# Third landing buffer for the value-stage inputs, zero-fill moved to the vector engine, tensor-engine warm-up and earlier first products, reordered vector tail

A Trainium2 kernel in raw Bass for eight cores, reviewed for correctness before it was run.

## The reference

~~~python
import numpy as np
import jax
import jax.numpy as jnp
def _softmax(x, axis=-1):
    return jax.nn.softmax(x, axis=axis)
def _gelu(x):
    return jax.nn.gelu(x, approximate=True)
def _silu(x):
    return jax.nn.silu(x)
def _sigmoid(x):
    return jax.nn.sigmoid(x)
def _layernorm(x, axis=-1, eps=1e-5):
    m = jnp.mean(x, axis=axis, keepdims=True)
    v = jnp.var(x, axis=axis, keepdims=True)
    return (x - m) / jnp.sqrt(v + eps)
def _scatter_add(tgt, idx, src, axis=0):
    return tgt.at[idx].add(src)
def _segment_sum(src, seg, n):
    return jax.ops.segment_sum(src, seg, n)
kernel_name = 'mk_seq_postln_d1_jaxref_1024_9dcb24'
def setup_inputs(seed: int = 0):
    np.random.seed(seed)
    _w = jnp.asarray
    def _L0_attn_setup():
        import jax, jax.numpy as jnp
        import numpy as np
        B, S, D = (4, 2048, 1024)
        key = jax.random.key(seed)
        k1, k2 = jax.random.split(key)
        x = jax.random.normal(k1, (B, S, D), dtype=jnp.float32)
        W = jax.random.normal(k2, (2 * D, D), dtype=jnp.float32) * 0.02
        return {'x': x, 'W': W}
    _L0_attn_in = _L0_attn_setup()
    def _L0_ffn_setup():
        import jax, jax.numpy as jnp
        import numpy as np
        DIM = 1024
        def _reference_tuple_inner(x, W_r, W_k, W_v, mu_r, mu_k):
            B, T, C = x.shape
            x_prev = jnp.concatenate([jnp.zeros((B, 1, C), x.dtype), x[:, :-1, :]], axis=1)
            xr = mu_r * x + (1.0 - mu_r) * x_prev
            xk = mu_k * x + (1.0 - mu_k) * x_prev
            r = jax.nn.sigmoid(jnp.einsum('btc,dc->btd', xr, W_r))
            k = jnp.einsum('btc,dc->btd', xk, W_k)
            k_act = jnp.square(jax.nn.relu(k))
            out = r * jnp.einsum('btc,dc->btd', k_act, W_v)
            new_state = x[:, -1, :]
            return (out, new_state)
        key = jax.random.key(seed)
        ks = jax.random.split(key, 6)
        B, T, C = (8, 2048, DIM)
        x = jax.random.normal(ks[0], (B, T, C), dtype=jnp.float32)
        s = 1.0 / np.sqrt(C)
        W_r = jax.random.uniform(ks[1], (C, C), jnp.float32, -s, s)
        W_k = jax.random.uniform(ks[2], (C, C), jnp.float32, -s, s)
        W_v = jax.random.uniform(ks[3], (C, C), jnp.float32, -s, s)
        mu_r = jax.random.uniform(ks[4], (C,), jnp.float32)
        mu_k = jax.random.uniform(ks[5], (C,), jnp.float32)
        return {'x': x, 'W_r': W_r, 'W_k': W_k, 'W_v': W_v, 'mu_r': mu_r, 'mu_k': mu_k}
    _L0_ffn_in = _L0_ffn_setup()
    _d = {
        "L0_attn_x": _L0_attn_in["x"],
        "L0_attn_W": _L0_attn_in["W"],
        "L0_ffn_W_r": _L0_ffn_in["W_r"],
        "L0_ffn_W_k": _L0_ffn_in["W_k"],
        "L0_ffn_W_v": _L0_ffn_in["W_v"],
        "L0_ffn_mu_r": _L0_ffn_in["mu_r"],
        "L0_ffn_mu_k": _L0_ffn_in["mu_k"],
    }
    _x0 = _d["L0_attn_x"]
    _d["L0_attn_x"] = jax.random.normal(jax.random.fold_in(jax.random.key(seed), 1), (8, 2048, 1024), dtype=_x0.dtype)
    del _x0
    return _d
def reference(L0_attn_x, L0_attn_W, L0_ffn_W_r, L0_ffn_W_k, L0_ffn_W_v, L0_ffn_mu_r, L0_ffn_mu_k):
    def _L0_attn_ref(x, W):
        import jax, jax.numpy as jnp
        import numpy as np
        B, S, D = (4, 2048, 1024)
        d = x.shape[-1]
        kv = x @ W.T
        K, V = (kv[..., :d], kv[..., d:])
        n = x.shape[-2]
        causal = jnp.tril(jnp.ones((n, n), dtype=bool))
        mask = jnp.where(causal, jnp.float32(0.0), -jnp.inf).astype(x.dtype)
        scores = jnp.einsum('bqd,bkd->bqk', x, K) + mask
        attn = jax.nn.softmax(scores, axis=-1)
        return x + jnp.einsum('bqk,bkd->bqd', attn, V)
    def _L0_ffn_ref(x, W_r, W_k, W_v, mu_r, mu_k):
        import jax, jax.numpy as jnp
        import numpy as np
        DIM = 1024
        def _reference_tuple_inner(x, W_r, W_k, W_v, mu_r, mu_k):
            B, T, C = x.shape
            x_prev = jnp.concatenate([jnp.zeros((B, 1, C), x.dtype), x[:, :-1, :]], axis=1)
            xr = mu_r * x + (1.0 - mu_r) * x_prev
            xk = mu_k * x + (1.0 - mu_k) * x_prev
            r = jax.nn.sigmoid(jnp.einsum('btc,dc->btd', xr, W_r))
            k = jnp.einsum('btc,dc->btd', xk, W_k)
            k_act = jnp.square(jax.nn.relu(k))
            out = r * jnp.einsum('btc,dc->btd', k_act, W_v)
            new_state = x[:, -1, :]
            return (out, new_state)
        return _reference_tuple_inner(x, W_r, W_k, W_v, mu_r, mu_k)[0]
    x = L0_attn_x
    x = _layernorm(x + _L0_attn_ref(x, L0_attn_W), axis=-1)
    x = _layernorm(x + _L0_ffn_ref(x, L0_ffn_W_r, L0_ffn_W_k, L0_ffn_W_v, L0_ffn_mu_r, L0_ffn_mu_k), axis=-1)
    return x
~~~

## The kernel before

This version passed the check below.

Parts that the change does not touch are left out, as marked.

~~~python
import contextlib
import itertools
import numpy as np
import concourse.bass as bass
import concourse.mybir as mybir
from concourse.bass_utils import run_bass_kernel_spmd
F32 = mybir.dt.float32
BF16 = mybir.dt.bfloat16
AF = mybir.ActivationFunctionType
ALU = mybir.AluOpType
AX = mybir.AxisListType
S, D = 2048, 1024
NCH = D // 128
NQ = S // 128
EPS = 1e-5
BASE = 16_416
KB = 1024
NST = 5
NROW = 6
STG_B = 513 * 4 + 12
ORDER = [15, 3, 14, 2, 13, 1, 0, 12, 11, 10, 9, 8, 7, 6, 5, 4]
LAST = ORDER[-1]
POS = {q: p for p, q in enumerate(ORDER)}
def build_program():
    nc = bass.Bass("TRN2", target_bir_lowering=False)
    def din(name, shape):
        return nc.dram_tensor(name, shape, F32, kind="ExternalInput").ap()
# ... lines 28 to 33 left out
    y_d = nc.dram_tensor("y", [S, D], F32, kind="ExternalOutput").ap()
    x1_d = nc.dram_tensor("x1", [S, D], F32, kind="Internal").ap()
    x1t_d = nc.dram_tensor("x1t", [D, S + 128], F32, kind="Internal").ap()
    wc_d = nc.dram_tensor("wc", [3, 2, 7, 512, 512], BF16, kind="Internal").ap()
    ka_d = nc.dram_tensor("ka", [D, S], F32, kind="Internal").ap()
    r_d = nc.dram_tensor("r", [S, D], F32, kind="Internal").ap()
    def at(name, shape, dt, off):
        return nc.alloc_sbuf_tensor_at(name, shape, dt, offset=BASE + off, align_bytes=4).ap()
    def hilo(name, n, w, off):
        hi = at(name + "H", [128, n * w], BF16, off).rearrange("p (c w) -> p c w", w=w)
        lo = at(name + "L", [128, n * w], BF16, off + 2 * n * w).rearrange("p (c w) -> p c w", w=w)
        return hi, lo
    oA, oB, oC, oD, oE, oF, oG = 0, 32 * KB, 64 * KB, 96 * KB, 128 * KB, 160 * KB, 176 * KB
    oST = 192 * KB
    oX = oST + NST * STG_B
    oM = oX + 4 * KB
    K = [hilo("K0", 8, 512, oA), hilo("K1", 8, 512, oB), hilo("K2", 8, 512, oC), hilo("K3", 8, 512, oE)]
    V = [hilo("V0", 4, 1024, oA + 16 * KB), hilo("V1", 4, 1024, oB + 16 * KB),
         hilo("V2", 4, 1024, oC + 16 * KB), hilo("V3", 4, 1024, oF)]
    WK, WV = hilo("WK", 8, 1024, oD), hilo("WV", 8, 1024, oE)
    XP = [hilo("XP0", 8, 512, oF), hilo("XP1", 8, 512, oG), hilo("XP2", 8, 512, oF), hilo("XP3", 8, 512, oG)]
    XQ = [hilo("XQ0", 8, 512, oE + 16 * KB), hilo("XQ1", 8, 512, oE),
          hilo("XQ2", 8, 512, oE + 16 * KB), XP[3]]
    STG = [at(f"STG{i}", [128, 513], F32, oST + i * STG_B) for i in range(NST)]
    PROB = at("PROB", [128, 2048], F32, oD)
    PROBS = at("PROBS", [128, 512], F32, oD + 28 * KB)
    PH = [at(f"PH{i}", [128, 1024], BF16, o) for i, o in enumerate([oD + 24 * KB, oD + 26 * KB, oST + 4 * STG_B])]
    PT = [at(f"PT{i}", [128, 1024], BF16, o) for i, o in enumerate([oD + 8 * KB, oD + 10 * KB, oD + 30 * KB])]
    Z = [at(f"Z{i}", [128, 1024], F32, oD + 12 * KB + i * 4 * KB) for i in range(2)]
    XTS = [at(f"XTS{i}", [128, 512], F32, oD + 20 * KB + i * 2 * KB) for i in range(2)]
    UT = at("UT", [128, 1024], F32, oX)
    def seven(name, w, off):
        return at(name, [128, 7 * w], BF16, off).rearrange("p (m w) -> p m w", w=w)
    UNIT_AT = [oC, oC + 16 * KB, oC, oC + 16 * KB, oC, oC + 16 * KB, oG, oC + 16 * KB, oG, oF, oE + 16 * KB, oG]
    UO = {o: (seven(f"UO{o}H", 512, o), seven(f"UO{o}L", 512, o + 7 * KB)) for o in sorted(set(UNIT_AT))}
    def unit_out(u):
        return UO[UNIT_AT[u]]
    def slots(name, offs):
        return [at(f"{name}{m}", [128, 4096], BF16, o).rearrange("p (h c w) -> p h c w", h=2, w=512)
                for m, o in enumerate(offs)]
    WA = slots("WA", [oE + 16 * KB, oE + 24 * KB, oG + 8 * KB, oF + 8 * KB, oF, oC, oG])
    WB = slots("WB", [oA, oA + 8 * KB, oD + 16 * KB, oA + 24 * KB, oA + 16 * KB, oB + 24 * KB, oD + 8 * KB])
    W = [WA, WB, WA]
    AC = [[(seven(f"AC{b}{p}H", 256, o), seven(f"AC{b}{p}L", 256, o + 3584)) for p, o in enumerate(offs)]
          for b, offs in enumerate([[oD + 24 * KB, oC + 8 * KB, oC + 15 * KB, oC + 22 * KB],
                                    [oE, oE + 7 * KB, oB + 8 * KB, oB + 15 * KB]])]
    TP = [at(f"TP{i}", [128, 1024], F32, o) for i, o in enumerate([oD + 4 * KB, oB, oB + 4 * KB])]
    SU = [at(f"SU{i}", [128, 1024], F32, o) for i, o in enumerate([oX, oD])]
    SN = [at(f"SN{i}", [128, 512], F32, o) for i, o in enumerate([oE + 14 * KB, oC + 29 * KB, oD + 4 * KB])]
    OUT = [at(f"OUT{i}", [128, 512], F32, o) for i, o in enumerate([oD + 6 * KB, oB + 22 * KB, oST + 4 * STG_B])]
    RR = [at(f"RR{i}", [128, 1024], F32, oA + o * KB) for i, o in enumerate([0, 4, 24, 28, 8, 12])]
    X1 = [at(f"X1_{i}", [128, 1024], F32, o)
          for i, o in enumerate([oA + 16 * KB, oA + 20 * KB, oB + 24 * KB, oB + 28 * KB, oD + 8 * KB, oD + 12 * KB])]
    IDN = at("IDN", [128, 128], F32, oM)
    MASK = at("MASK", [128, 128], F32, oM + 512)
    MUR = at("MUR", [128, NCH], F32, oM + 1024)
    MUK = at("MUK", [128, NCH], F32, oM + 1056)
    NEGM = [at(f"NEGM{i}", [128, 1], F32, oM + 1088 + 4 * i) for i in range(3)]
    MX4 = at("MX4", [128, 4], F32, oM + 1104)
    Z4 = [at(f"Z4_{i}", [128, 4], F32, oM + (1120, 1336, 1352)[i]) for i in range(3)]
    ZC = at("ZC", [128, 1], F32, oM + 1136)
    RZ = [at(f"RZ{i}", [128, 1], F32, oM + 1140 + 4 * i) for i in range(2)]
    BN = at("BN", [128, 12], F32, oM + 1152)
    MV = [at(f"MV{i}", [128, 2], F32, oM + 1200 + 8 * i) for i in range(2)]
    VE = [at(f"VE{i}", [128, 1], F32, oM + 1216 + 4 * i) for i in range(2)]
    RS = [at(f"RS{i}", [128, 1], F32, oM + 1224 + 4 * i) for i in range(2)]
    NEGH = at("NEGH", [128, 1], F32, oM + 1232)
    CONST0 = nc.alloc_sbuf_tensor_at("CONST0", [128, 1], F32, offset=BASE + oM + 1236, align_bytes=4)
    nc.const_aps.register(F32, 0.0, CONST0.ap())
    NM = [at(f"NM{i}", [128, 1], F32, oM + 1240 + 4 * i) for i in range(2)]
    NB = [at(f"NB{i}", [128, 1], F32, oM + 1248 + 4 * i) for i in range(2)]
    SM = [at(f"SM{i}", [128, 1], F32, oM + 1256 + 4 * i) for i in range(2)]
    SQ = [at(f"SQ{i}", [128, 1], F32, oM + 1264 + 4 * i) for i in range(2)]
    MUR1 = at("MUR1", [128, NCH], F32, oM + 1272)
    MUK1 = at("MUK1", [128, NCH], F32, oM + 1304)
    ZERO = at("ZERO", [128, 512], F32, oX)
    PS = [nc.alloc_psum_tensor(f"ps{i}", [128, 512], F32).ap() for i in range(8)]
    stack = contextlib.ExitStack()
    def sem(name):
        return stack.enter_context(nc.semaphore(name))
    ld_c = sem("ld_c")
    ld_st = [sem(f"ld_st{i}") for i in range(NST)]
    ld_z, st_x1, st_xt = ([sem(f"{n}{i}") for i in range(2)] for n in ("ld_z", "st_x1", "st_xt"))
    st_zero = sem("st_zero")
    st_w = {o: sem(f"st_w{o // KB}") for o in sorted(set(UNIT_AT))}
    ld_w = [sem(f"ld_w{i}") for i in range(3)]
    ld_wg = sem("ld_wg")
    ld_t = [sem(f"ld_t{i}") for i in range(2)]
    ld_pt = [sem(f"ld_pt{i}") for i in range(3)]
    st_o = [sem(f"st_o{i}") for i in range(3)]
    ld_r, ld_x1, st_y = ([sem(f"{n}{i}") for i in range(NROW)] for n in ("ld_r", "ld_x1", "st_y"))
    pe_p, pe_s, pe_t, pe_pv = sem("pe_p"), sem("pe_s"), sem("pe_t"), sem("pe_pv")
    pe_m = {m: sem(f"pe_m{m}") for m in range(1, 8)}
    v_step, v_st, v_p, v_pt = sem("v_step"), sem("v_st"), sem("v_p"), sem("v_pt")
    v_negm, v_z, v_var, v_x1 = sem("v_negm"), sem("v_z"), sem("v_var"), sem("v_x1")
    v_ut, v_w, v_mx, v_ac = sem("v_ut"), sem("v_w"), sem("v_mx"), sem("v_ac")
    v_c = {k: sem(f"v_c{k}") for k in (11, 22, 21, 12)}
    v_u = {k: sem(f"v_u{k}") for k in (2, 3, 4)}
    v_last = sem("v_last")
    v_rm, v_y, v_init = sem("v_rm"), sem("v_y"), sem("v_init")
    a_st, a_p, a_pt, a_exp, a_xt = sem("a_st"), sem("a_p"), sem("a_pt"), sem("a_exp"), sem("a_xt")
    a_w, a_mx, a_ac, a_u1, a_y = sem("a_w"), sem("a_mx"), sem("a_ac"), sem("a_u1"), sem("a_y")
    a_re, a_ka, a_sig = sem("a_re"), sem("a_ka"), sem("a_sig")
    a_sm, a_nm, a_sq = sem("a_sm"), sem("a_nm"), sem("a_sq")
    g_rs, g_nb, g_s, g_add = sem("g_rs"), sem("g_nb"), sem("g_s"), sem("g_add")
    g_step, g_zero = sem("g_step"), sem("g_zero")
    def xs(tt, cc, x):
        return "st", x0_d[cc * 128:(cc + 1) * 128, tt * 512:(tt + 1) * 512], x[0][:, cc, :], x[1][:, cc, :]
    def ws(d, h, cc, w):
        c = slice(h * 512, (h + 1) * 512)
        return "st", d[cc * 128:(cc + 1) * 128, c], w[0][:, cc, c], w[1][:, cc, c]
    CH = []
    N = {}
    def add(name, items):
        N[name] = (len(CH), len(CH) + len(items))
        CH.extend(items)
    def unit(u):
        d, p = (fk_d, fr_d, fv_d)[u // 4], u % 4
        add(f"u{u}", [("w", d[c * 128:(c + 1) * 128, h * 512:(h + 1) * 512], u) for c in (p, p + 4) for h in range(2)])
    def mixed(x):
        tt, p = 3 - x % 16 // 4, x % 4
        add(f"m{x}", [("m", x1t_d[c * 128:(c + 1) * 128, tt * 512 + 127:tt * 512 + 640], 2 * x + e)
                      for e, c in enumerate((p + 4, p))])
    add("first", [y for cc in range(NCH) for y in (xs(0, cc, XP[0]), ws(wk_d, 0, cc, WK), ws(wk_d, 1, cc, WK))])
    add("wv", [ws(wv_d, h, cc, WV) for h in range(2) for cc in range(NCH)])
    add("x1", [xs(1, cc, XP[1]) for cc in range(NCH)])
    unit(0)
    unit(1)
    add("x2", [xs(2, cc, XP[2]) for cc in range(NCH)])
    for u in range(2, 9):
        unit(u)
    add("x3", [xs(3, cc, XP[3]) for cc in range(NCH)])
    unit(9)
    unit(10)
# ... lines 168 to 175 left out
    for n in range(len(CH)):
# ... lines 177 to 180 left out
        last[i] = n
    def landed(wait, n):
        wait(ld_st[PLACE[n]], 16 * NTH[n])
    n_plain = list(itertools.accumulate(1 if c[0] == "st" else 0 for c in CH))
    def plain(n):
# ... lines 186 to 188 left out
    CASTS = {11: N["xq1a"], 10: N["xq1b"]}
    MIXES = {ORDER[11 + x]: x for x in range(4)}
# ... lines 191 to 203 left out
    FIRST = [(15, 0), (15, 1), (15, 2), (15, 3), (3, 0)]
    SCORES = {15: [(14, 0), (14, 1)], 3: [(14, 2), (14, 3), (2, 0)], 14: [(13, 0), (13, 1)],
# ... lines 206 to 217 left out
    def there(q, g):
        if q == 0:
            return 2
        p = before(q)
        while p is not None and (G(p) <= g or (p > 3) != (q > 3)):
            p = before(p)
        return p
    def stored(wait, units):
        for u in units:
            wait(st_w[UNIT_AT[u]], 32 * UNIT_AT[:u + 1].count(UNIT_AT[u]))
    PTI, NPT, OLDPT, PHI, OLDPH, lastt, lasth = [], [], [], [], [], {}, {}
    for k in range(40):
# ... lines 230 to 236 left out
        lastt[i], lasth[j] = k, k
    def turned(wait, k):
        wait(ld_pt[PTI[k]], 16 * NPT[k])
    def at_once(q):
        return 2 if q > 7 or q < 4 else 1
    def t_x(q, i):
        return 2 * POS[q] + i
    def t_bank(q, i):
        return PS[5] if q == 15 else PS[4 + i]
    def stage(n):
        return n // 8
    def tokens(n):
        return (3 - n % 8 // 2) * 512
    PROD = {1: (2, 0), 2: (0, 1), 3: (6, 2), 4: (1, 6), 5: (3, 3), 6: (4, 4), 7: (5, 5)}
    ORDER_P = (1, 2, 6, 7, 5, 4, 3)
    QUARTERS = [(i, j, u) for u in range(2) for i, j in ((0, 0), (1, 1), (1, 0), (0, 1))]
    BANKS = (0, 1, 2, 3, 6, 7)
    BANKS8 = (4, 5, 2, 3, 6, 7, 0, 1)
    def bank(n, k):
        t = 7 * n + ORDER_P.index(k)
        return PS[BANKS[t % 6] if t < 14 else BANKS8[(t - 14) % 8]]
    def kept(wait, n):
        for i in range(3):
            wait(st_o[i], 16 * ((n - i + 2) // 3))
    def product_read(wait, n, k):
        if k == 1:
            wait(a_u1, n + 1)
        elif k in (6, 7, 5):
            wait(v_u[{6: 2, 7: 3, 5: 4}[k]], n + 1)
        else:
            wait(v_c[{2: 11, 4: 21, 3: 12}[k]], n + 1)
    def summed(g):
        return 8 * (g // 4) + (3, 4, 7, 8)[g % 4]
    def tp(x):
        return TP[0] if x < 4 else TP[1 + x % 2]
    def su(x):
        return SU[0] if x < 4 else SU[x % 2]
    def pair_free(wait, x):
        if x >= 6:
            wait(v_ac, 2 * (x - 1))
        elif x >= 4:
            wait(pe_s, 40)
        elif x > 0:
            wait(v_ac, 2 * x)
        else:
            wait(v_pt, first(8) + 3)
    def sync_program(sy):
        def store_unit(u):
            sy.wait_ge(v_w, u + 1)
            o, p = unit_out(u), u % 4
            for h in range(2):
                dst = wc_d[u // 4, h, :, p * 128:(p + 1) * 128, :].rearrange("m p w -> p m w")
                sy.dma_start(out=dst, in_=o[h]).then_inc(st_w[UNIT_AT[u]], 16)
        def load(n):
# ... lines 291 to 299 left out
            sy.dma_start(out=dst, in_=CH[n][1]).then_inc(ld_st[PLACE[n]], 16)
            if OLD[n] is not None and CH[OLD[n]][0] == "w" and OLD[n] + 1 == N[f"u{CH[OLD[n]][2]}"][1]:
                store_unit(CH[OLD[n]][2])
        def load_half(s, m, h, done):
# ... lines 304 to 306 left out
            for h in range(2):
                load_half(s, m, h, done)
        def load_unit(x):
            if x < 32:
                for n in range(*N[f"m{x}"]):
                    load(n)
                return
            pair_free(sy.wait_ge, x)
            b, p = x // 4 - 8, x % 4
            t0 = (3 - b) * 512
            for e, c in enumerate((p + 4, p)):
                sy.dma_start(out=tp(x)[:, e * 512:(e + 1) * 512],
                             in_=ka_d[c * 128:(c + 1) * 128, t0:t0 + 512]).then_inc(ld_t[x % 2], 16)
        def store_out(o):
            b, (i, j, u) = o // 8, QUARTERS[o % 8]
            t0 = tokens(2 * b) + i * 256
            if b < 4:
                sy.wait_ge(a_ka, o + 1)
                r0 = j * 512 + u * 256
                dst = ka_d[r0:r0 + 256, t0:t0 + 256].rearrange("(t p) s -> p t s", p=128)
                sy.dma_start(out=dst, in_=OUT[o % 3].rearrange("p (t s) -> p t s", s=256)).then_inc(st_o[o % 3], 16)
            else:
                sy.wait_ge(a_sig, o - 32 + 1)
                dst = r_d[t0 + u * 128:t0 + u * 128 + 128, j * 512:(j + 1) * 512]
                sy.dma_start(out=dst, in_=OUT[o % 3]).then_inc(st_o[o % 3], 16)
        def row0(g):
            n, i = 16 + g // 2, 1 - g % 2
            return tokens(n) + i * 256 + n % 2 * 128
        def load_rows(g):
            if g >= NROW:
                sy.wait_ge(st_y[g % NROW], 16 * (g // NROW))
            else:
                sy.wait_ge(pe_m[(6, 5, 4)[g // 2]], 16)
            kept(sy.wait_ge, 40 + g // 4 * 8)
            t = row0(g)
            sy.dma_start(out=RR[g % NROW], in_=r_d[t:t + 128, :]).then_inc(ld_r[g % NROW], 16)
            sy.dma_start(out=X1[g % NROW], in_=x1_d[t:t + 128, :]).then_inc(ld_x1[g % NROW], 16)
        def store_rows(g):
# ... lines 345 to 349 left out
            for h in range(2):
                c = slice(h * 512, (h + 1) * 512)
                sy.wait_ge(v_y, h + 1)
                sy.dma_start(out=y_d[t:t + 128, c], in_=X1[g % NROW][:, c]).then_inc(st_y[g % NROW], 16)
        for n in range(12):
# ... lines 355 to 371 left out
        for q in ORDER:
# ... lines 373 to 388 left out
            elif q == 9:
# ... lines 390 to 393 left out
                sy.wait_ge(st_zero, 32)
                load_unit(0)
                load_unit(1)
            elif q == 8:
                load_slot(0, 1, ld_w[0])
            elif q == 7:
                load_unit(2)
                load_slot(0, 5, ld_w[0])
            elif q == 6:
                load_unit(3)
                stored(sy.wait_ge, range(12))
                load_slot(0, 6, ld_wg)
            elif q == 5:
                load_slot(0, 2, ld_wg)
                for i in range(2):
                    sy.wait_ge(st_xt[i], 16 * (POS[7] + 1))
                load_unit(4)
        for x in (5, 6, 7):
            load_unit(x)
        for b in range(12):
            s = b // 4
            for u in range(2):
                y, t = 4 * b + 4 + 2 * u, 2 * (b - 8) + u
                def refill(y):
                    x = y + 4 if y + 4 < 32 else y + 2
                    if 32 <= x < 48 or y + 4 < 32:
                        if x == 8:
                            for i in range(2):
                                sy.wait_ge(st_xt[i], 16 * 16)
                        if x == 32:
                            kept(sy.wait_ge, 32)
                        load_unit(x)
                def store(k):
                    store_out(8 * b + k)
                    if k in (0, 2, 3, 5, 6) and b % 4 < 3:
                        i = 5 * (b % 4) + (0, 2, 3, 5, 6).index(k)
                        if i == 0 and b == 0:
                            sy.wait_ge(pe_pv, 40)
                            sy.wait_ge(pe_s, 40)
                        elif i == 0:
                            sy.wait_ge(pe_m[3], 8)
                        elif i == 10 and b == 2:
                            for j in range(2):
                                sy.wait_ge(st_x1[j], 16 * 8)
                        if i < 14:
                            load_half(s + 1, (0, 1, 4, 5, 3, 6, 2)[i // 2], i % 2, ld_w[s + 1])
                    if b == 7 and k == 5:
                        load_rows(0)
                        load_rows(1)
                if s < 2:
                    store(4 * u)
                    if y > 4:
                        refill(y)
                    store(4 * u + 1)
                    if y == 4:
                        refill(y)
                    store(4 * u + 2)
                    refill(y + 1)
                    store(4 * u + 3)
                else:
                    refill(y)
                    if t > 0:
                        store_rows(2 * t - 2)
                        store_rows(2 * t - 1)
                    else:
                        load_rows(2)
                        load_rows(3)
                    refill(y + 1)
                    if t == 0:
                        load_rows(4)
                        load_rows(5)
                    if t > 0 and 2 * t + 4 < 16:
                        load_rows(2 * t + 4)
                        load_rows(2 * t + 5)
# ... lines 468 to 471 left out
    def gpsimd_program(gp):
        done = [0]
        def step(ins):
            ins.then_inc(g_step, 1)
            done[0] += 1
            gp.wait_ge(g_step, done[0])
        def load_z(q):
            gp.dma_start(out=Z[POS[q] % 2], in_=xtok_d[q * 128:(q + 1) * 128, :]).then_inc(ld_z[POS[q] % 2], 16)
# ... lines 480 to 483 left out
                    gp.wait_ge(a_y, m - 17)
                step(gp.tensor_scalar(VE[m % 2], SQ[m % 2], 1.0 / D, EPS, op0=ALU.mult, op1=ALU.add))
            else:
                gp.wait_ge(v_var, m + 1 if m < 16 else 17)
            gp.tensor_tensor(RS[m % 2], VE[m % 2], NEGH, op=ALU.pow).then_inc(g_rs, 1)
            if 16 <= m < 31:
                gp.wait_ge(g_rs, m + 1)
                gp.tensor_tensor(NB[m % 2], NM[m % 2], RS[m % 2], op=ALU.mult).then_inc(g_nb, 1)
        def sums(x):
            if x < 32:
                gp.wait_ge(v_mx, 2 * x + 2)
            else:
                gp.wait_ge(ld_t[x % 2], 32 * ((x - 32) // 2 + 1))
            if x < 5:
                if x > 0:
                    gp.wait_ge(v_ac, 2 * x)
                else:
                    gp.wait_ge(v_w, 12)
            elif x == 5:
                gp.wait_ge(v_pt, 40)
            else:
                gp.wait_ge(v_ac, 2 * (x - 1))
            a12, a22, a11, a21 = (tp(x)[:, k * 256:(k + 1) * 256] for k in range(4))
            s1, s2, s3, s4 = (su(x)[:, k * 256:(k + 1) * 256] for k in range(4))
            step(gp.tensor_tensor(s1, a21, a22, op=ALU.add))
            gp.tensor_tensor(s3, a11, a21, op=ALU.subtract)
            step(gp.tensor_tensor(s2, s1, a11, op=ALU.subtract))
            gp.tensor_tensor(s4, a12, s2, op=ALU.subtract).then_inc(g_s, 1)
        adds = [0]
        def residual(b, k):
            i, j, u = QUARTERS[k]
            g = 4 * (b - 8) + 2 * u + 1 - i
            c = slice(j * 512, (j + 1) * 512)
            gp.wait_ge(ld_x1[g % NROW], 16 * (g // NROW + 1))
            adds[0] += 1
            gp.wait_ge(v_rm, adds[0])
            gp.tensor_tensor(X1[g % NROW][:, c], X1[g % NROW][:, c], RR[g % NROW][:, c], op=ALU.add).then_inc(g_add, 1)
        gp.wait_ge(pe_p, 8)
        gp.memset(ZERO, 0.0).then_inc(g_zero, 1)
        gp.wait_ge(g_zero, 1)
        for i in range(2):
            dst = x1t_d[i * 512:(i + 1) * 512, 0:128].rearrange("(c p) s -> p c s", p=128)
            gp.dma_start(out=dst, in_=ZERO.rearrange("p (c s) -> p c s", s=128)).then_inc(st_zero, 16)
        gp.wait_ge(v_init, 1)
        gp.wait_ge(pe_p, 64)
        load_z(ORDER[0])
        load_z(ORDER[1])
        for m, q in enumerate(ORDER):
            x = MIXES[after(q)] if after(q) in MIXES else None
            rstd(m)
            if q == LAST:
                sums(4)
# ... lines 536 to 560 left out
            if t < 7:
                residual(b, k + 2)
                residual(b, k + 3)
        rstd(30)
        rstd(31)
    def tensor_program(te):
        def triple(out, a, b, at_first, at_last):
            te.matmul(out, a[0], b[0], start=at_first, stop=False)
            te.matmul(out, a[0], b[1], start=False, stop=False)
            return te.matmul(out, a[1], b[0], start=False, stop=at_last)
        def staged(n):
            te.wait_ge(v_st, plain(n))
        for cc in range(NCH):
            staged(3 * cc + 1)
            for j in range(8):
                if j == 4:
                    staged(3 * cc + 2)
                c = slice(j * 128, (j + 1) * 128)
                mm = triple(PS[j], (WK[0][:, cc, c], WK[1][:, cc, c]),
                            (XP[0][0][:, cc, :], XP[0][1][:, cc, :]), cc == 0, cc == NCH - 1)
                if cc == NCH - 1:
                    mm.then_inc(pe_p, 1)
        for ss in range(2, 16):
            kind, h, tt = proj(ss)
            for cc in range(NCH):
                if ss < 4:
                    staged(N["wv"][0] + 8 * (ss - 2) + cc)
                elif ss % 4 == 0:
                    staged(N[f"x{tt}"][0] + cc)
                for j in range(4):
                    if cc == 0:
                        te.wait_ge(v_p, 4 * (ss - 2) + j + 1)
                    x = XP[tt]
                    if kind == "K":
                        c = slice((4 * h + j) * 128, (4 * h + j + 1) * 128)
                        a = (WK[0][:, cc, c], WK[1][:, cc, c])
                        b = (x[0][:, cc, :], x[1][:, cc, :])
                    else:
                        a = tuple(y[:, cc, j * 128:(j + 1) * 128] for y in x)
                        b = tuple(y[:, cc, h * 512:(h + 1) * 512] for y in WV)
                    mm = triple(PS[(ss % 2) * 4 + j], a, b, cc == 0, cc == NCH - 1)
                    if cc == NCH - 1:
                        mm.then_inc(pe_p, 1)
        def scores(blocks):
            for q, g in blocks:
                if (q, g) in ((11, 0), (7, 0), (3, 0)):
                    staged(N[{11: "xq2", 7: "xq1b", 3: "xq0"}[q]][1] - 1)
                x = XQ[q // 4]
                c = slice((q % 4) * 128, (q % 4 + 1) * 128)
                w, p = wid(q, g), there(q, g)
                if p is not None:
                    te.wait_ge(a_exp, first(p) + g + 1)
                elif q == 15 and g < 3:
                    te.wait_ge(v_p, 60)
                else:
# ... lines 616 to 622 left out
        def flip_x(q, i):
# ... lines 624 to 627 left out
            elif e == 1:
                te.wait_ge(a_xt, 1)
            elif q == 3 and i == 0:
                te.wait_ge(a_exp, first(2) + 1)
            elif q == 14:
# ... lines 633 to 639 left out
        def product(n, k, parts=(0, 1, 2, 3)):
# ... lines 641 to 644 left out
            if 0 in parts:
                if k == 1 and n in (0, 8, 16):
                    te.wait_ge(ld_w[s], 32 * (5 if s == 0 else 7))
                elif k == 6 and u == 0:
                    te.wait_ge(v_ac, 8 * b + 8)
                elif k == 4 and n == 0:
                    te.wait_ge(ld_wg, 32 * 2)
# ... lines 652 to 661 left out
            for t in range(2 if s == 0 else 1):
                for p in parts:
                    if k in (1, 2) and u == 0 and t == 0:
                        te.wait_ge(v_ac, 8 * b + 2 * p + 1)
                    if s == 0:
                        c = slice((2 * u + t) * 128, (2 * u + t + 1) * 128)
# ... lines 668 to 673 left out
            if 3 in parts:
                mm.then_inc(pe_m[k], 1)
        te.wait_ge(ld_c, 64)
        scores(FIRST)
# ... lines 678 to 728 left out
    def vector_program(ve):
# ... lines 730 to 736 left out
        def low_st(a, b):
            for n in range(a, b):
                _, _, hi, lo = CH[n]
                ve.wait_ge(a_st, plain(n))
                minus(lo, hi, STG[PLACE[n]][:, 0:512]).then_inc(v_st, 1)
        def low_p(ss):
            kind, h, tt = proj(ss)
            for j in range(4):
                ve.wait_ge(a_p, 4 * ss + j + 1)
                ps = PS[(ss % 2) * 4 + j]
                if kind == "K":
                    minus(K[tt][1][:, 4 * h + j, :], K[tt][0][:, 4 * h + j, :], ps).then_inc(v_p, 1)
                else:
                    c = slice(h * 512, (h + 1) * 512)
                    minus(V[tt][1][:, j, c], V[tt][0][:, j, c], ps).then_inc(v_p, 1)
        def flat(t, a, b):
# ... lines 753 to 756 left out
        def weight_1(u):
# ... lines 758 to 766 left out
            ve.tensor_tensor(UT[:, 512:1024], b22, UT[:, 0:512], op=ALU.subtract).then_inc(v_ut, 1)
            for m, f in enumerate((b11, b21, b22)):
                ve.wait_ge(a_w, 5 * u + m + 1)
                minus(ol[:, m, :], oh[:, m, :], f)
            ve.wait_ge(v_ut, 2 * u + 1)
            ve.wait_ge(a_w, 5 * u + 4)
            step(minus(flat(ol, 3, 5), flat(oh, 3, 5), UT))
        def weight_2(u):
            b11, b12, b21, b22, oh, ol = unit_parts(u)
            ve.tensor_tensor(UT[:, 0:512], b22, b12, op=ALU.subtract)
            ve.tensor_tensor(UT[:, 512:1024], b21, UT[:, 512:1024], op=ALU.subtract).then_inc(v_ut, 1)
            ve.wait_ge(v_ut, 2 * u + 2)
            ve.wait_ge(a_w, 5 * u + 5)
            minus(flat(ol, 5, 7), flat(oh, 5, 7), UT).then_inc(v_w, 1)
        def weight_unit(u):
            weight_1(u)
            weight_2(u)
        ve.memset(NEGH, -0.5)
        ve.memset(CONST0.ap(), 0.0).then_inc(v_init, 1)
        low_st(0, 34)
        low_p(0)
        low_p(1)
        low_st(34, 40)
        low_p(2)
        low_st(40, 48)
        weight_unit(0)
        low_p(3)
        weight_unit(1)
        low_p(4)
        low_st(*N["x2"])
# ... lines 797 to 867 left out
        def low_unit(x):
            hi, lo = AC[x // 4 % 2][x % 4]
            ve.wait_ge(a_ac, 2 * x + 1)
            minus(flat(lo, 0, 3), flat(hi, 0, 3), tp(x)[:, 0:768]).then_inc(v_ac, 1)
            ve.wait_ge(a_ac, 2 * x + 2)
            minus(flat(lo, 3, 7), flat(hi, 3, 7), su(x)).then_inc(v_ac, 1)
        ve.wait_ge(ld_c, 64)
        for mu, mu1 in ((MUR, MUR1), (MUK, MUK1)):
# ... lines 876 to 919 left out
        gated = [0]
        def add_up(out, a, ps, count):
            ve.tensor_tensor(out, a, ps, op=ALU.add).then_inc(count, 1)
        def u2(n):
            ve.wait_ge(pe_m[6], n + 1)
            ve.wait_ge(a_u1, n + 1)
            if n > 0:
                ve.wait_ge(v_c[12], n)
            add_up(SN[1], SN[0], bank(n, 6), v_u[2])
        def u3(n):
            ve.wait_ge(pe_m[7], n + 1)
            ve.wait_ge(v_u[2], n + 1)
            if n > 0:
# ... lines 933 to 937 left out
        def quarter(b, k):
# ... lines 939 to 945 left out
            elif o >= 67:
                ve.wait_ge(v_rm, o - 66)
            ve.wait_ge(pe_m[{11: 2, 22: 5, 21: 4, 12: 3}[c]], n + 1)
            if c == 11:
                ve.wait_ge(a_u1, n + 1)
            else:
                ve.wait_ge(v_u[{22: 3, 21: 3, 12: 4}[c]], n + 1)
            add_up(OUT[o % 3], SN[{11: 0, 22: 2, 21: 2, 12: 1}[c]], bank(n, {11: 2, 22: 5, 21: 4, 12: 3}[c]), v_c[c])
            if s == 2:
                g = 4 * (b - 8) + 2 * u + 1 - i
                rr = RR[g % NROW][:, j * 512:(j + 1) * 512]
                ve.wait_ge(ld_r[g % NROW], 16 * (g // NROW + 1))
                ve.wait_ge(v_c[c], n + 1)
                ve.tensor_tensor(rr, rr, OUT[o % 3], op=ALU.mult).then_inc(v_rm, 1)
        def early(g, j, sums):
            ve.wait_ge(ld_x1[g % NROW], 16 * (g // NROW + 1))
            c = slice(j * 512, (j + 1) * 512)
            rr, x1 = RR[g % NROW][:, c], X1[g % NROW][:, c]
            step(ve.tensor_tensor(OUT[1 + j], rr, sums, op=ALU.mult))
            step(ve.tensor_tensor(x1, x1, OUT[1 + j], op=ALU.add))
        def late(g, j, ps):
            c = slice(j * 512, (j + 1) * 512)
            rr, x1 = RR[g % NROW][:, c], X1[g % NROW][:, c]
            step(ve.tensor_tensor(OUT[1 + j], rr, ps, op=ALU.mult))
            return ve.tensor_tensor(x1, x1, OUT[1 + j], op=ALU.add)
        for b in range(12):
            for u in range(2):
# ... lines 973 to 989 left out
                if n == 23:
                    ve.wait_ge(v_u[3], 24)
                    early(14, 0, SN[2])
                    ve.wait_ge(g_add, 29)
                    ve.bn_stats(BN[:, 0:6], X1[15 % NROW][:, 0:512])
                quarter(b, k + 1)
                u4(n)
                if y < 48:
                    low_unit(y + 1)
                if n < 23:
                    quarter(b, k + 2)
                if y + 3 < 32:
                    mix(y + 3)
                if n < 23:
                    quarter(b, k + 3)
        x1 = X1[15 % NROW]
        ve.wait_ge(v_u[4], 24)
        early(15, 1, SN[1])
        ve.wait_ge(pe_m[4], 24)
        late(14, 0, bank(23, 4)).then_inc(v_last, 1)
        ve.wait_ge(pe_m[3], 24)
        step(late(15, 1, bank(23, 3)))
        step(ve.bn_stats(BN[:, 6:12], x1[:, 512:1024]))
        step(ve.bn_aggr(MV[1], BN))
        ve.wait_ge(g_rs, 30)
        ve.tensor_scalar_add(VE[1], MV[1][:, 1:2], EPS).then_inc(v_var, 1)
        ve.wait_ge(g_rs, 32)
        for h in range(2):
            part = x1[:, h * 512:(h + 1) * 512]
            ve.tensor_scalar(part, part, MV[1][:, 0:1], RS[1], op0=ALU.subtract, op1=ALU.mult).then_inc(v_y, 1)
    def scalar_program(sc):
        def high_st(a, b):
            for n in range(a, b):
                landed(sc.wait_ge, n)
                sc.copy(CH[n][2], STG[PLACE[n]][:, 0:512]).then_inc(a_st, 1)
        def high_p(ss):
            kind, h, tt = proj(ss)
            for j in range(4):
                sc.wait_ge(pe_p, 4 * ss + j + 1)
                ps = PS[(ss % 2) * 4 + j]
                if kind == "K":
                    sc.copy(K[tt][0][:, 4 * h + j, :], ps).then_inc(a_p, 1)
# ... lines 1032 to 1035 left out
        def weight_unit(u):
# ... lines 1037 to 1040 left out
            stored(sc.wait_ge, [v for v in range(u) if UNIT_AT[v] == UNIT_AT[u]][-1:])
            for m, k in enumerate((0, 2, 3)):
                landed(sc.wait_ge, n + k)
                sc.copy(oh[:, m, :], STG[PLACE[n + k]][:, 0:512]).then_inc(a_w, 1)
            for h in range(2):
                sc.wait_ge(v_ut, 2 * u + h + 1)
                sc.copy(flat(oh, 3 + 2 * h, 5 + 2 * h), UT).then_inc(a_w, 1)
        sc.wait_ge(v_init, 1)
        sc.copy(SM[0], NEGH)
        high_st(0, 34)
# ... lines 1051 to 1109 left out
        def scale(x):
            mu = MUK if x < 16 else MUR
            pair_free(sc.wait_ge, x)
            for e, n in enumerate(range(*N[f"m{x}"])):
                cc = x % 4 + 4 * (1 - e)
                landed(sc.wait_ge, n)
                sc.activation(out=tp(x)[:, e * 512:(e + 1) * 512], in_=STG[PLACE[n]][:, 1:513],
                              func=AF.Identity, scale=mu[:, cc:cc + 1]).then_inc(a_mx, 1)
        def high_pieces(x):
# ... lines 1119 to 1121 left out
                turned(sc.wait_ge, first(7) - 2)
            elif x == 1:
                sc.wait_ge(pe_pv, first(8) + 3)
            elif x == 4:
                sc.wait_ge(pe_s, 40)
            elif x == 7:
                sc.wait_ge(pe_pv, 40)
            elif b >= 2 and p == 0:
                sc.wait_ge(pe_m[3], 2 * b - 2)
            if x < 32:
                sc.wait_ge(v_mx, 2 * x + 2)
            else:
                sc.wait_ge(ld_t[x % 2], 32 * ((x - 32) // 2 + 1))
            sc.copy(flat(AC[b % 2][p][0], 0, 3), tp(x)[:, 0:768]).then_inc(a_ac, 1)
        def high_sums(x):
            sc.wait_ge(g_s, x + 1)
            sc.copy(flat(AC[x // 4 % 2][x % 4][0], 3, 7), su(x)).then_inc(a_ac, 1)
        def high_unit(x):
            high_pieces(x)
            high_sums(x)
        sc.wait_ge(ld_c, 64)
        def high_probs(q, a, b):
            for g in range(a, min(b, G(q))):
                high_p_t(q, g)
        def softmax(blocks, nxt):
            chunks = ended(blocks)
            if nxt is not None and nxt not in chunks:
                high_probs(nxt, 0, 2)
            for c in chunks:
                for g in range(G(c)):
                    expo(c, g)
                    if c == nxt and g == min(1, G(c) - 1):
                        high_probs(c, 0, at_once(c))
        softmax(FIRST, 15)
        for q in ORDER:
# ... lines 1157 to 1169 left out
            if q in MIXES:
                scale(MIXES[q])
            if G(q) > 1 and q < 15:
                rows_t(prev, 0)
                rows_t(prev, 1)
# ... lines 1175 to 1188 left out
        def copy_u1(n):
            sc.wait_ge(pe_m[1], n + 1)
            if n > 0:
                sc.wait_ge(v_u[2], n)
            sc.copy(SN[0], bank(n, 1)).then_inc(a_u1, 1)
        def finish(b, k):
            i, j, u = QUARTERS[k]
# ... lines 1196 to 1265 left out
_NC_CACHE = []
# ... lines 1267 to 1284 left out
~~~

## The change

The change gives the third product stage a third landing buffer, so the `ka` units from 38 on are fetched one unit further ahead. The zero tile is now filled by the vector engine at the very start. It serves the padding store and also feeds ten dummy matmuls that keep the tensor engine busy while the first chunks load. The first high-by-high products start as soon as the rounded halves exist, and the last rows' vector work is reordered so that row 14 is released sooner.

~~~diff
--- before.py
+++ after.py
@@ -76,9 +76,9 @@
     W = [WA, WB, WA]
     AC = [[(seven(f"AC{b}{p}H", 256, o), seven(f"AC{b}{p}L", 256, o + 3584)) for p, o in enumerate(offs)]
           for b, offs in enumerate([[oD + 24 * KB, oC + 8 * KB, oC + 15 * KB, oC + 22 * KB],
                                     [oE, oE + 7 * KB, oB + 8 * KB, oB + 15 * KB]])]
-    TP = [at(f"TP{i}", [128, 1024], F32, o) for i, o in enumerate([oD + 4 * KB, oB, oB + 4 * KB])]
+    TP = [at(f"TP{i}", [128, 1024], F32, o) for i, o in enumerate([oD + 4 * KB, oB, oB + 4 * KB, oD + 16 * KB])]
     SU = [at(f"SU{i}", [128, 1024], F32, o) for i, o in enumerate([oX, oD])]
     SN = [at(f"SN{i}", [128, 512], F32, o) for i, o in enumerate([oE + 14 * KB, oC + 29 * KB, oD + 4 * KB])]
     OUT = [at(f"OUT{i}", [128, 512], F32, o) for i, o in enumerate([oD + 6 * KB, oB + 22 * KB, oST + 4 * STG_B])]
     RR = [at(f"RR{i}", [128, 1024], F32, oA + o * KB) for i, o in enumerate([0, 4, 24, 28, 8, 12])]
@@ -117,9 +117,9 @@
     st_zero = sem("st_zero")
     st_w = {o: sem(f"st_w{o // KB}") for o in sorted(set(UNIT_AT))}
     ld_w = [sem(f"ld_w{i}") for i in range(3)]
     ld_wg = sem("ld_wg")
-    ld_t = [sem(f"ld_t{i}") for i in range(2)]
+    ld_t = [sem(f"ld_t{i}") for i in range(3)]
     ld_pt = [sem(f"ld_pt{i}") for i in range(3)]
     st_o = [sem(f"st_o{i}") for i in range(3)]
     ld_r, ld_x1, st_y = ([sem(f"{n}{i}") for i in range(NROW)] for n in ("ld_r", "ld_x1", "st_y"))
     pe_p, pe_s, pe_t, pe_pv = sem("pe_p"), sem("pe_s"), sem("pe_t"), sem("pe_pv")
@@ -129,15 +129,15 @@
     v_ut, v_w, v_mx, v_ac = sem("v_ut"), sem("v_w"), sem("v_mx"), sem("v_ac")
     v_c = {k: sem(f"v_c{k}") for k in (11, 22, 21, 12)}
     v_u = {k: sem(f"v_u{k}") for k in (2, 3, 4)}
     v_last = sem("v_last")
-    v_rm, v_y, v_init = sem("v_rm"), sem("v_y"), sem("v_init")
+    v_rm, v_y, v_init, v_zero = sem("v_rm"), sem("v_y"), sem("v_init"), sem("v_zero")
     a_st, a_p, a_pt, a_exp, a_xt = sem("a_st"), sem("a_p"), sem("a_pt"), sem("a_exp"), sem("a_xt")
     a_w, a_mx, a_ac, a_u1, a_y = sem("a_w"), sem("a_mx"), sem("a_ac"), sem("a_u1"), sem("a_y")
     a_re, a_ka, a_sig = sem("a_re"), sem("a_ka"), sem("a_sig")
     a_sm, a_nm, a_sq = sem("a_sm"), sem("a_nm"), sem("a_sq")
     g_rs, g_nb, g_s, g_add = sem("g_rs"), sem("g_nb"), sem("g_s"), sem("g_add")
-    g_step, g_zero = sem("g_step"), sem("g_zero")
+    g_step = sem("g_step")
     def xs(tt, cc, x):
         return "st", x0_d[cc * 128:(cc + 1) * 128, tt * 512:(tt + 1) * 512], x[0][:, cc, :], x[1][:, cc, :]
     def ws(d, h, cc, w):
         c = slice(h * 512, (h + 1) * 512)
@@ -266,14 +266,22 @@
         else:
             wait(v_c[{2: 11, 4: 21, 3: 12}[k]], n + 1)
     def summed(g):
         return 8 * (g // 4) + (3, 4, 7, 8)[g % 4]
+    def tp_at(x):
+        return 0 if x < 4 else 1 + x % 2 if x < 38 else (3, 1, 2)[(x - 38) % 3]
     def tp(x):
-        return TP[0] if x < 4 else TP[1 + x % 2]
+        return TP[tp_at(x)]
+    def keys_landed(wait, x):
+        wait(ld_t[tp_at(x) - 1], 32 * [tp_at(i) for i in range(32, x + 1)].count(tp_at(x)))
     def su(x):
         return SU[0] if x < 4 else SU[x % 2]
     def pair_free(wait, x):
-        if x >= 6:
+        if x >= 39:
+            wait(v_ac, 2 * (x - 2))
+        elif x == 38:
+            wait(pe_m[3], 16)
+        elif x >= 6:
             wait(v_ac, 2 * (x - 1))
         elif x >= 4:
             wait(pe_s, 40)
         elif x > 0:
@@ -315,9 +323,9 @@
             b, p = x // 4 - 8, x % 4
             t0 = (3 - b) * 512
             for e, c in enumerate((p + 4, p)):
                 sy.dma_start(out=tp(x)[:, e * 512:(e + 1) * 512],
-                             in_=ka_d[c * 128:(c + 1) * 128, t0:t0 + 512]).then_inc(ld_t[x % 2], 16)
+                             in_=ka_d[c * 128:(c + 1) * 128, t0:t0 + 512]).then_inc(ld_t[tp_at(x) - 1], 16)
         def store_out(o):
             b, (i, j, u) = o // 8, QUARTERS[o % 8]
             t0 = tokens(2 * b) + i * 256
             if b < 4:
@@ -414,9 +422,9 @@
             s = b // 4
             for u in range(2):
                 y, t = 4 * b + 4 + 2 * u, 2 * (b - 8) + u
                 def refill(y):
-                    x = y + 4 if y + 4 < 32 else y + 2
+                    x = y + 4 if y + 4 < 32 else y + 2 if y < 36 else y + 3
                     if 32 <= x < 48 or y + 4 < 32:
                         if x == 8:
                             for i in range(2):
                                 sy.wait_ge(st_xt[i], 16 * 16)
@@ -450,8 +458,10 @@
                     store(4 * u + 2)
                     refill(y + 1)
                     store(4 * u + 3)
                 else:
+                    if t == 0:
+                        load_unit(38)
                     refill(y)
                     if t > 0:
                         store_rows(2 * t - 2)
                         store_rows(2 * t - 1)
@@ -492,9 +502,9 @@
         def sums(x):
             if x < 32:
                 gp.wait_ge(v_mx, 2 * x + 2)
             else:
-                gp.wait_ge(ld_t[x % 2], 32 * ((x - 32) // 2 + 1))
+                keys_landed(gp.wait_ge, x)
             if x < 5:
                 if x > 0:
                     gp.wait_ge(v_ac, 2 * x)
                 else:
@@ -518,10 +528,9 @@
             adds[0] += 1
             gp.wait_ge(v_rm, adds[0])
             gp.tensor_tensor(X1[g % NROW][:, c], X1[g % NROW][:, c], RR[g % NROW][:, c], op=ALU.add).then_inc(g_add, 1)
         gp.wait_ge(pe_p, 8)
-        gp.memset(ZERO, 0.0).then_inc(g_zero, 1)
-        gp.wait_ge(g_zero, 1)
+        gp.wait_ge(v_zero, 1)
         for i in range(2):
             dst = x1t_d[i * 512:(i + 1) * 512, 0:128].rearrange("(c p) s -> p c s", p=128)
             gp.dma_start(out=dst, in_=ZERO.rearrange("p (c s) -> p c s", s=128)).then_inc(st_zero, 16)
         gp.wait_ge(v_init, 1)
@@ -569,11 +578,25 @@
             te.matmul(out, a[0], b[1], start=False, stop=False)
             return te.matmul(out, a[1], b[0], start=False, stop=at_last)
         def staged(n):
             te.wait_ge(v_st, plain(n))
+        warm = ZERO.bitcast(BF16)
+        te.wait_ge(v_zero, 1)
+        for _ in range(10):
+            te.matmul(PS[7], warm[:, 0:128], warm[:, 0:512], start=True, stop=True)
+        te.wait_ge(a_st, 2)
+        for j in range(4):
+            te.matmul(PS[j], WK[0][:, 0, j * 128:(j + 1) * 128], XP[0][0][:, 0, :], start=True, stop=False)
+        staged(1)
+        for j in range(4):
+            c = slice(j * 128, (j + 1) * 128)
+            te.matmul(PS[j], WK[0][:, 0, c], XP[0][1][:, 0, :], start=False, stop=False)
+            te.matmul(PS[j], WK[1][:, 0, c], XP[0][0][:, 0, :], start=False, stop=False)
         for cc in range(NCH):
             staged(3 * cc + 1)
             for j in range(8):
+                if cc == 0 and j < 4:
+                    continue
                 if j == 4:
                     staged(3 * cc + 2)
                 c = slice(j * 128, (j + 1) * 128)
                 mm = triple(PS[j], (WK[0][:, cc, c], WK[1][:, cc, c]),
@@ -780,8 +803,9 @@
             minus(flat(ol, 5, 7), flat(oh, 5, 7), UT).then_inc(v_w, 1)
         def weight_unit(u):
             weight_1(u)
             weight_2(u)
+        ve.memset(ZERO, 0.0).then_inc(v_zero, 1)
         ve.memset(NEGH, -0.5)
         ve.memset(CONST0.ap(), 0.0).then_inc(v_init, 1)
         low_st(0, 34)
         low_p(0)
@@ -1003,11 +1027,11 @@
                 if n < 23:
                     quarter(b, k + 3)
         x1 = X1[15 % NROW]
         ve.wait_ge(v_u[4], 24)
-        early(15, 1, SN[1])
         ve.wait_ge(pe_m[4], 24)
         late(14, 0, bank(23, 4)).then_inc(v_last, 1)
+        early(15, 1, SN[1])
         ve.wait_ge(pe_m[3], 24)
         step(late(15, 1, bank(23, 3)))
         step(ve.bn_stats(BN[:, 6:12], x1[:, 512:1024]))
         step(ve.bn_aggr(MV[1], BN))
@@ -1130,9 +1154,9 @@
                 sc.wait_ge(pe_m[3], 2 * b - 2)
             if x < 32:
                 sc.wait_ge(v_mx, 2 * x + 2)
             else:
-                sc.wait_ge(ld_t[x % 2], 32 * ((x - 32) // 2 + 1))
+                keys_landed(sc.wait_ge, x)
             sc.copy(flat(AC[b % 2][p][0], 0, 3), tp(x)[:, 0:768]).then_inc(a_ac, 1)
         def high_sums(x):
             sc.wait_ge(g_s, x + 1)
             sc.copy(flat(AC[x // 4 % 2][x % 4][0], 3, 7), su(x)).then_inc(a_ac, 1)
~~~

## The check

The check is the build for the chip, then a run in the instruction-level simulator with its race detector on. The run must end, and the outputs must be finite and agree with the reference within bounds. The ways it can end:

A. it passes
B. a data race: two accesses to the same memory (SBUF, PSUM or DRAM) that nothing orders, a PSUM bank conflict among them
C. a semaphore race: a wait that different increments can meet, or an increment or clear that is not ordered with a wait and can change what the wait sees
D. deadlock or hang: instructions wait on each other for ever, whether the build finds the cycle, the simulator stops, or the run times out
E. NaN or inf turns up in an output or on the way
F. wrong values: finite, but they differ from the reference by more than the check allows
G. a read of memory that was never written or still holds another tile's data, or an access out of bounds
H. the build refuses the kernel: no space, an operand or instruction that the hardware rules do not allow, or a check of the builder such as low-precision accumulation
I. the chip stops the program with an error

## The review, before the run

**TP[3] memory.** The new tile covers `oD + 16 KB` to `oD + 20 KB`.
- The overlapping tiles are the low half of `WK` (the projection phase), `Z[1]` (the attention phase) and `WB[2]` (16 to 24 KB, stage 1).
- The stage 2 neighbours are `X1[4]` and `X1[5]` at 8 to 16 KB and `AC` from 24 KB. Neither touches it.
- The first load is unit 38, behind `wait(pe_m[3], 16)`. Stage 1 is n = 8..15 and `ORDER_P` ends with 3, so the sixteenth increment follows every read of `WB`. The weight DMA is ordered before those reads by `ld_w[s]`.

**Rotation.** `tp_at` gives 36→1, 37→2, 38→3, 39→1, 40→2, 41→3 and so on to 47→3.
- From 39 on, the previous user of a buffer is x−3.
- `wait(v_ac, 2 * (x - 2))` means units 0..x−3 are finished: 74 for x = 39 covers unit 36, and 76 for x = 40 covers unit 37.
- The second `v_ac` of a unit follows `a_ac`, which follows `g_s`. The scalar, GpSimd and vector reads are therefore all done before the refill.
- `SU` keeps two buffers, and `sums` still waits `v_ac` 2(x−1) for it.

**ld_t counts.** Each unit adds 32.
- `keys_landed` gives 32, 64, 96 for units 32, 34, 36, then 128 for 39.
- Buffer 3 counts 32, 64, 96, 128 for 38, 41, 44, 47.
- Only one unit per semaphore is in flight, because a refill waits for the consumers of the previous one. No wait can be met by the wrong increments.

**Which units are loaded.** `refill(y)` uses y+2 up to y = 35, which yields 32..37. The explicit `load_unit(38)` runs once at t = 0. Then y+3 yields 39 for y = 36 up to 47 for y = 44, and y = 45 gives 48, which is skipped. No unit is missed or repeated. The `kept(sy.wait_ge, 32)` at x = 32 still precedes every read of `ka_d`.

**Deadlock in sync.** `refill(36)` waited for `v_ac` 74 before and still does; `refill(37)` still waits for 76. The only new wait is `pe_m[3]` 16. The preceding `store_out(63)` waits for the last sigmoid output, which already needs that product.

**ZERO.** The vector engine writes it first and signals `v_zero`; GpSimd's DMA and the tensor engine both wait for that.
- `UT` reuses the same bytes from `weight_unit(0)` on. The vector engine gets there after `low_p(2)`, which depends on `a_p` and so on `pe_p`, after the warm-up reads.
- Whatever ordered `UT` against the zero store is untouched. It is in lines not shown, and `st_zero` still counts 32.

**Warm-up and first products.** The dummies write only `PS[7]`. The real group there opens with `start=True` at cc = 0, j = 7, so the zeros are discarded.
- `a_st` 2 covers chunks 0 and 1: the high half of `XP[0]` chunk 0 and columns 0..511 of `WK`. These are exactly what j = 0..3 read.
- `staged(1)` waits `v_st` 2 for the low halves.
- Each of banks 0..3 has one `start=True`, then the same hi·lo and lo·hi terms in the old order. The `continue` skips only cc = 0, j < 4, where no `pe_p` increment belongs, so `pe_p` counts are unchanged.

**Vector tail.** `late(14, 0)` uses `OUT[1]`, `RR[2]`, `X1[2]`; `early(15, 1)` uses `OUT[2]`, `RR[3]`, `X1[3]`, `SN[1]`. They are disjoint. `v_u[4]` is still waited for first, and the steps in `early` order `OUT[2]` before `late(15, 1)` reuses it. The last tensor-engine product does not depend on `early`. A hidden scalar scratch in `SN[1]` after `v_last` would be a new race, but a 512-wide tile is an unlikely place.

**Numerics.** The terms and their order are unchanged.

**Least trust.** `ZERO.bitcast(BF16)` is the weakest place. It narrows the element size, and the method does not appear elsewhere in the code shown. Both slices used fit whether or not the last dimension doubles.

Chances: A 88%, B 4%, C 1%, D 2%, E 0.5%, F 1%, G 1%, H 2%, I 0.5%.

Forecast: A

## The result

The version passed the check. It also gave the right result on a Trainium2 chip.

## Which parts matter

Each of these was run through the same check:

- the change without its part at lines 275 to 418 (from `if x >= 6:`) of the kernel before: failed with a data race ("RaceCondition: Single-core race (core 0) / WRITE(TP3_138) without proper synchronization with prior op WRITE(TP3_138) that updates ld_t0 to 112, but this WRITE only waited on ld_t0 >= 96. Both are SDMA packets (numbered per (queue, engine) ring, over the whole run, in the order their producers registered them): prior is packets on HWDGE queue of SP (qSPDynamicHW) engines 0,1,2,3,4,5,6,7,8,9,10,11,12,13,14,15 (#390 on engine 0); current is packets on HWDGE queue of SP (qSPDynamicHW) engines 0,1,2,3,4,5,6,7,8,9,10,11,12,13,14,15 (#392 on engine 0): same ri")

## Why

**One load per unit.** The run with a part left out decides this place. Without the changes from `if x >= 6:` to the refill rule, the old `y + 2` rule, the old `pair_free` and the old `ld_t[x % 2]` increment come back, while the explicit `load_unit(38)` stays.

At t = 0, y is 36, so `refill(36)` computes 38 and loads unit 38 a second time. Units 32, 34 and 36 have brought `ld_t0` to 96, and the first DMA of the first load of 38 takes it to 112. The second load waits only on the old `wait(v_ac, 2 * (x - 1))`, which is 74. That covers unit 36 and hence `ld_t0` at 96, but not the first load of 38. The report says exactly this: two writes of TP3, 112 against 96. Packets 390 and 392 also fit, since each load issues two DMAs.

In the full change, `y + 2 if y < 36 else y + 3` gives 37 at y = 35 and 39 at y = 36, and the explicit load supplies the 38 between them. The range ends with 47 at y = 44; y = 45 gives 48, which `32 <= x < 48` drops.

**Reuse of the three buffers.** `(3, 1, 2)[(x - 38) % 3]` puts 38, 39, 40 in tiles 3, 1, 2, so from 39 on the previous tenant is x - 3. `wait(v_ac, 2 * (x - 2))` means that units 0 to x - 3 are finished. Unit 39 waits for 74, which includes both increments of unit 36. The second of these follows `a_ac`, which follows `g_s`, so the reads of all three engines are done. A threshold of `2 * (x - 3)` would be 72 for unit 39 and would not cover unit 36 (not run).

**First use of TP[3].** It lies on half of `WB[2]`. `wait(pe_m[3], 16)` counts n = 0 to 15, so all of stage 1 has been read. `store_out(63)` stands earlier in the sync program and waits for `a_sig` 32, so this wait may be partly redundant; no run separates the two.

**Landing counts.** `keys_landed` counts units per buffer, and the increment uses the same `tp_at(x) - 1`. Unit 38 no longer waits for unit 36 to be consumed, so with parity indexing both could be in flight on `ld_t[0]`. A count of 96 could then be met by increments of the wrong unit (not run).

**Warm-up and first products.** The ten dummies write only `PS[7]`, and the real group there opens with `cc == 0` as start, so the zeros do not survive. Banks 0 to 3 each get one `start=True`, and the two low terms follow with `start=False` in the old order per bank. A start flag on a low term would have cleared the bits and lost the high product (not run). `a_st` 2 covers the first `XP[0]` chunk and the first half row of `WK`; a wait for 1 would leave the `WK` half unordered (not run).

**ZERO.** The vector engine fills it before anything else and raises `v_zero`. `UT` shares its bytes, but `weight_unit(0)` follows `low_p(0)`, whose wait leads through `a_p` to `pe_p`, and so past the dummies.

**Tail.** `late(14, 0, ...)` and `early(15, 1, SN[1])` use different `OUT`, `RR` and `X1` tiles, and `v_u[4]` is still awaited first.

**Not settled.** The part left out bundles three edits, and its failure shows only the double load. No run isolates the new `pair_free` thresholds, the per-buffer semaphores, the warm-up or the tail order. Those rest on reading and on the pass of the whole.

## On a chip

Correctness on the chip is settled for the reported run, which gave the right result, but neither that nor the simulator pass shows that the dummies raise the tensor engine's clock. By the Trainium skill's page on TensorE, the clock rises after about 3.4 µs of activity in a free-running window; ten cold 512-column matmuls at 426.7 ns make about 4.3 µs, so the gain is plausible but not shown.

## The review in hindsight

The review was right. The deciding step was listing the units actually loaded: "`refill(y)` uses y+2 up to y = 35, which yields 32..37. The explicit `load_unit(38)` runs once at t = 0. Then y+3 yields 39 for y = 36". Its conclusion, "No unit is missed or repeated", is the property whose loss the run with a part left out reports as a race on TP3.

The thresholds were worked out with the right numbers too: 74 covers unit 36 and 76 covers unit 37, under the three-buffer rotation. The counts 32, 64, 96 for units 32, 34 and 36 agree with the 96 in the race report, whose run had the old parity increment; the 128 for unit 39 is not tested by it.

The place it trusted least, `ZERO.bitcast(BF16)`, was a fair doubt about the builder, and the build accepted it. The one place known to be fragile is the agreement between the refill rule and the explicit load.

## What to carry to other kernels

When a buffer is added to a rotation so that loads run one unit further ahead, list every unit number the loop and any explicit extra load will issue, and check that each occurs once. An extra load beside an unshifted refill rule can issue one unit twice, and two DMAs into one tile have no order unless the second waits for the first's completion. Change the reuse threshold, the semaphore index and the refill index together, and check that each threshold names the previous tenant of that buffer. Give each buffer in flight its own completion semaphore: the Trainium skill's DMA page says that with a shared one, a later DMA's increments can meet the wait meant for an earlier one.
